# Bounded in-flight indirect DMAs on the Pool queue for the token scatter and the expert-row gather, with the graph-combine slot loop unrolled in Python

A Trainium2 kernel in raw Bass, reviewed for correctness before it was run.

## The reference

~~~python
import numpy as np
import jax
import jax.numpy as jnp
def _softmax(x, axis=-1):
    return jax.nn.softmax(x, axis=axis)
def _gelu(x):
    return jax.nn.gelu(x, approximate=True)
def _silu(x):
    return jax.nn.silu(x)
def _sigmoid(x):
    return jax.nn.sigmoid(x)
def _layernorm(x, axis=-1, eps=1e-05):
    m = jnp.mean(x, axis=axis, keepdims=True)
    v = jnp.var(x, axis=axis, keepdims=True)
    return (x - m) / jnp.sqrt(v + eps)
def _scatter_add(tgt, idx, src, axis=0):
    return tgt.at[idx].add(src)
def _segment_sum(src, seg, n):
    return jax.ops.segment_sum(src, seg, n)
kernel_name = 'mk_adj_ffn_d2_adj_r2_27ba50'
def setup_inputs(seed: int=0):
    np.random.seed(seed)
    _w = jnp.asarray
    def _rec_inputs():
        import jax
        import jax.numpy as jnp
        _gk = jax.random.key(seed)
        x = -0.000929 + 1 * jax.random.normal(jax.random.fold_in(_gk, 1), (64, 128, 128), jnp.float32)
        _a = jax.random.bernoulli(jax.random.fold_in(_gk, 2), 0.125, (128, 128))
        _a = jnp.logical_or(_a, jnp.eye(128, dtype=bool))
        adj = _a.astype(jnp.int32)
        return (x, adj)
    x, adj = _rec_inputs()
    def _L0_gnn_setup():
        import jax, jax.numpy as jnp
        import numpy as np
        ALPHA = 0.2
        EPS = 1e-06
        key = jax.random.key(seed)
        ks = jax.random.split(key, 8)
        B, N, D, H = (2, 1024, 128, 8)
        dh = D // H
        x = jax.random.normal(ks[0], (B, N, D), dtype=jnp.float32)
        adj = jax.random.randint(ks[1], (N, N), 0, 2, dtype=jnp.int32)
        adj = jnp.maximum(adj, jnp.eye(N, dtype=jnp.int32))
        p = jax.random.uniform(ks[2], (B, N, N), dtype=jnp.float32)
        prior = p / jnp.sum(p, axis=-1, keepdims=True)
        W = jax.random.normal(ks[3], (H, D, dh), dtype=jnp.float32) * (1.0 / np.sqrt(D))
        a_src = jax.random.normal(ks[4], (H, dh), dtype=jnp.float32) * (1.0 / np.sqrt(dh))
        a_dst = jax.random.normal(ks[5], (H, dh), dtype=jnp.float32) * (1.0 / np.sqrt(dh))
        beta_tilde = jnp.ones((), dtype=jnp.float32)
        W_out = jax.random.normal(ks[6], (D, D), dtype=jnp.float32) * (1.0 / np.sqrt(D))
        return {'x': x, 'adj': adj, 'prior': prior, 'W': W, 'a_src': a_src, 'a_dst': a_dst, 'beta_tilde': beta_tilde, 'W_out': W_out}
    _L0_gnn_all = _L0_gnn_setup()
    _L0_gnn_in = {k: v for k, v in _L0_gnn_all.items() if k in ('W', 'a_src', 'a_dst', 'beta_tilde', 'W_out')}
    del _L0_gnn_all
    def _L0_ffn_setup():
        import jax, jax.numpy as jnp
        import numpy as np
        B, S, D, F, E, K = (8, 1024, 128, 512, 8, 2)
        key = jax.random.key(seed)
        ks = jax.random.split(key, 10)
        s = 0.02
        return {'x': jax.random.normal(ks[0], (B, S, D), dtype=jnp.float32), 'Wr': jax.random.normal(ks[1], (D, E), dtype=jnp.float32) * s, 'W1s': jax.random.normal(ks[2], (D, F), dtype=jnp.float32) * s, 'b1s': jnp.zeros((F,), dtype=jnp.float32), 'W2s': jax.random.normal(ks[3], (F, D), dtype=jnp.float32) * s, 'b2s': jnp.zeros((D,), dtype=jnp.float32), 'W1p': jax.random.normal(ks[4], (E, D, F), dtype=jnp.float32) * s, 'b1p': jnp.zeros((E, F), dtype=jnp.float32), 'W2p': jax.random.normal(ks[5], (E, F, D), dtype=jnp.float32) * s, 'b2p': jnp.zeros((E, D), dtype=jnp.float32)}
    _L0_ffn_all = _L0_ffn_setup()
    _L0_ffn_in = {k: v for k, v in _L0_ffn_all.items() if k in ('Wr', 'W1s', 'b1s', 'W2s', 'b2s', 'W1p', 'b1p', 'W2p', 'b2p')}
    del _L0_ffn_all
    def _L1_gnn_setup():
        import jax, jax.numpy as jnp
        import numpy as np
        ALPHA = 0.2
        NEG_INF = -9000000000000000.0
        def _gat(inp, adj_mask, W, a):
            h = jnp.matmul(inp, W)
            F_ = h.shape[-1]
            f1 = jnp.matmul(h, a[:F_, 0])
            f2 = jnp.matmul(h, a[F_:, 0])
            e = jax.nn.leaky_relu(f1[:, :, None] + f2[:, None, :], ALPHA)
            if adj_mask is not None:
                e = jnp.where(adj_mask[None, :, :] > 0, e, NEG_INF)
            att = jax.nn.softmax(e, axis=2)
            h_prime = jnp.einsum('bij,bjf->bif', att, h)
            return jax.nn.elu(h_prime)
        key = jax.random.key(seed)
        ks = jax.random.split(key, 10)
        B, N, Fin, H, O = (16, 512, 128, 256, 128)
        def xavier(k, shape):
            fan_in, fan_out = (shape[0], shape[-1])
            bound = 1.414 * np.sqrt(6.0 / (fan_in + fan_out))
            return jax.random.uniform(k, shape, jnp.float32, -bound, bound)
        return {'x': jax.random.normal(ks[0], (B, N, Fin), jnp.float32), 'adj': jax.random.randint(ks[1], (N, N), 0, 2, jnp.int32), 'mlp1_w': xavier(ks[2], (Fin, H)), 'mlp1_b': jnp.zeros((H,), jnp.float32), 'mlp2_w': xavier(ks[3], (H, O)), 'mlp2_b': jnp.zeros((O,), jnp.float32), 'W_fc': xavier(ks[4], (H, H)), 'a_fc': xavier(ks[5], (2 * H, 1)), 'W_hand': xavier(ks[6], (O, O)), 'a_hand': xavier(ks[7], (2 * O, 1))}
    _L1_gnn_all = _L1_gnn_setup()
    _L1_gnn_in = {k: v for k, v in _L1_gnn_all.items() if k in ('mlp1_w', 'mlp1_b', 'mlp2_w', 'mlp2_b', 'W_fc', 'a_fc', 'W_hand', 'a_hand')}
    del _L1_gnn_all
    def _L1_ffn_setup():
        import jax, jax.numpy as jnp
        import numpy as np
        B, S, D = (8, 2048, 128)
        H = 4 * D
        CAPACITY = 0.5
        key = jax.random.key(seed)
        ks = jax.random.split(key, 6)
        x = jax.random.normal(ks[0], (B, S, D), dtype=jnp.float32)
        attention_mask = jnp.zeros((B, 1, 1, S), dtype=jnp.float32)
        wr = jax.random.normal(ks[1], (D, 1), dtype=jnp.float32) * 0.02
        br = jnp.zeros((1,), dtype=jnp.float32)
        w1 = jax.random.normal(ks[2], (D, H), dtype=jnp.float32) * 0.02
        b1 = jnp.zeros((H,), dtype=jnp.float32)
        w2 = jax.random.normal(ks[3], (H, D), dtype=jnp.float32) * 0.02
        b2 = jnp.zeros((D,), dtype=jnp.float32)
        return {'x': x, 'attention_mask': attention_mask, 'wr': wr, 'br': br, 'w1': w1, 'b1': b1, 'w2': w2, 'b2': b2}
    _L1_ffn_all = _L1_ffn_setup()
    _L1_ffn_in = {k: v for k, v in _L1_ffn_all.items() if k in ('attention_mask', 'wr', 'br', 'w1', 'b1', 'w2', 'b2')}
    del _L1_ffn_all
    return {'x': x, 'adj': adj, 'L0_gnn_W': _L0_gnn_in['W'], 'L0_gnn_a_src': _L0_gnn_in['a_src'], 'L0_gnn_a_dst': _L0_gnn_in['a_dst'], 'L0_gnn_beta_tilde': _L0_gnn_in['beta_tilde'], 'L0_gnn_W_out': _L0_gnn_in['W_out'], 'L0_ffn_Wr': _L0_ffn_in['Wr'], 'L0_ffn_W1s': _L0_ffn_in['W1s'], 'L0_ffn_b1s': _L0_ffn_in['b1s'], 'L0_ffn_W2s': _L0_ffn_in['W2s'], 'L0_ffn_b2s': _L0_ffn_in['b2s'], 'L0_ffn_W1p': _L0_ffn_in['W1p'], 'L0_ffn_b1p': _L0_ffn_in['b1p'], 'L0_ffn_W2p': _L0_ffn_in['W2p'], 'L0_ffn_b2p': _L0_ffn_in['b2p'], 'L1_gnn_mlp1_w': _L1_gnn_in['mlp1_w'], 'L1_gnn_mlp1_b': _L1_gnn_in['mlp1_b'], 'L1_gnn_mlp2_w': _L1_gnn_in['mlp2_w'], 'L1_gnn_mlp2_b': _L1_gnn_in['mlp2_b'], 'L1_gnn_W_fc': _L1_gnn_in['W_fc'], 'L1_gnn_a_fc': _L1_gnn_in['a_fc'], 'L1_gnn_W_hand': _L1_gnn_in['W_hand'], 'L1_gnn_a_hand': _L1_gnn_in['a_hand'], 'L1_ffn_attention_mask': _L1_ffn_in['attention_mask'], 'L1_ffn_wr': _L1_ffn_in['wr'], 'L1_ffn_br': _L1_ffn_in['br'], 'L1_ffn_w1': _L1_ffn_in['w1'], 'L1_ffn_b1': _L1_ffn_in['b1'], 'L1_ffn_w2': _L1_ffn_in['w2'], 'L1_ffn_b2': _L1_ffn_in['b2']}
def reference(x, adj, L0_gnn_W, L0_gnn_a_src, L0_gnn_a_dst, L0_gnn_beta_tilde, L0_gnn_W_out, L0_ffn_Wr, L0_ffn_W1s, L0_ffn_b1s, L0_ffn_W2s, L0_ffn_b2s, L0_ffn_W1p, L0_ffn_b1p, L0_ffn_W2p, L0_ffn_b2p, L1_gnn_mlp1_w, L1_gnn_mlp1_b, L1_gnn_mlp2_w, L1_gnn_mlp2_b, L1_gnn_W_fc, L1_gnn_a_fc, L1_gnn_W_hand, L1_gnn_a_hand, L1_ffn_attention_mask, L1_ffn_wr, L1_ffn_br, L1_ffn_w1, L1_ffn_b1, L1_ffn_w2, L1_ffn_b2):
    import jax
    import jax.numpy as jnp
    def _L0_gnn_ref(x, adj, prior, W, a_src, a_dst, beta_tilde, W_out):
        import jax, jax.numpy as jnp
        import numpy as np
        ALPHA = 0.2
        EPS = 1e-06
        B, N, D = x.shape
        x_proj = jnp.einsum('bnd,hdf->bhnf', x, W)
        e_src = jnp.einsum('bhnf,hf->bhn', x_proj, a_src)
        e_dst = jnp.einsum('bhnf,hf->bhn', x_proj, a_dst)
        e = jax.nn.leaky_relu(e_src[..., :, None] + e_dst[..., None, :], ALPHA)
        beta = jax.nn.softplus(beta_tilde)
        e = e + (beta * jnp.log(prior + EPS))[:, None, :, :]
        neg_inf = jnp.finfo(e.dtype).min
        e = jnp.where(adj[None, None, :, :] > 0, e, neg_inf)
        attn = jax.nn.softmax(e, axis=-1)
        h = jnp.einsum('bhij,bhjf->bhif', attn, x_proj)
        h = h.transpose(0, 2, 1, 3).reshape(B, N, D)
        return h @ W_out.T
    def _L0_ffn_ref(x, Wr, W1s, b1s, W2s, b2s, W1p, b1p, W2p, b2p):
        import jax, jax.numpy as jnp
        import numpy as np
        B, S, D, F, E, K = (8, 1024, 128, 512, 8, 2)
        gelu = lambda t: jax.nn.gelu(t, approximate=False)
        shared = gelu(x @ W1s + b1s) @ W2s + b2s
        rw = jax.nn.softmax(x @ Wr, axis=-1)
        topw, topi = jax.lax.top_k(rw, K)
        topw = topw / jnp.sum(topw, axis=-1, keepdims=True)
        mask = jnp.sum(jax.nn.one_hot(topi, E, dtype=topw.dtype) * topw[..., None], axis=-2)
        h = gelu(jnp.einsum('bsd,edf->bsef', x, W1p) + b1p)
        priv = jnp.einsum('bsef,efd->bsed', h, W2p) + b2p
        routed = jnp.einsum('bsed,bse->bsd', priv, mask)
        return shared + routed
    def _L1_gnn_ref(x, adj, mlp1_w, mlp1_b, mlp2_w, mlp2_b, W_fc, a_fc, W_hand, a_hand):
        import jax, jax.numpy as jnp
        import numpy as np
        ALPHA = 0.2
        NEG_INF = -9000000000000000.0
        def _gat(inp, adj_mask, W, a):
            h = jnp.matmul(inp, W)
            F_ = h.shape[-1]
            f1 = jnp.matmul(h, a[:F_, 0])
            f2 = jnp.matmul(h, a[F_:, 0])
            e = jax.nn.leaky_relu(f1[:, :, None] + f2[:, None, :], ALPHA)
            if adj_mask is not None:
                e = jnp.where(adj_mask[None, :, :] > 0, e, NEG_INF)
            att = jax.nn.softmax(e, axis=2)
            h_prime = jnp.einsum('bij,bjf->bif', att, h)
            return jax.nn.elu(h_prime)
        out = jax.nn.relu(jnp.matmul(x, mlp1_w) + mlp1_b)
        residual = out
        out = _gat(jax.nn.relu(out), None, W_fc, a_fc)
        out = jax.nn.elu(out) + residual
        out = jax.nn.relu(jnp.matmul(out, mlp2_w) + mlp2_b)
        residual = out
        out = _gat(jax.nn.relu(out), adj, W_hand, a_hand)
        out = jax.nn.elu(out) + residual
        return jax.nn.relu(out)
    def _L1_ffn_ref(x, attention_mask, wr, br, w1, b1, w2, b2):
        import jax, jax.numpy as jnp
        import numpy as np
        B, S, D = (8, 2048, 128)
        H = 4 * D
        CAPACITY = 0.5
        b, s, d = x.shape
        weights = (jnp.einsum('bsd,do->bso', x, wr) + br)[..., 0]
        k = max(1, int(CAPACITY * s))
        kk = k - 1 if k > 1 else 1
        _, idx = jax.lax.top_k(weights, k)
        sel_idx = idx[:, :kk]
        sel = jnp.take_along_axis(x, sel_idx[:, :, None], axis=1)
        h = jax.nn.gelu(jnp.einsum('bkd,dh->bkh', sel, w1) + b1)
        y = jnp.einsum('bkh,hd->bkd', h, w2) + b2
        w_sel = jnp.take_along_axis(weights, sel_idx, axis=1)
        y = y * w_sel[..., None]
        batch_idx = jnp.arange(b)[:, None]
        processed = jnp.zeros_like(x).at[batch_idx, sel_idx].set(y)
        return processed + x
    x = x + _L0_gnn_ref(_layernorm(x, axis=-1), adj, adj[None], L0_gnn_W, L0_gnn_a_src, L0_gnn_a_dst, L0_gnn_beta_tilde, L0_gnn_W_out)
    x = x + _L0_ffn_ref(_layernorm(x, axis=-1), L0_ffn_Wr, L0_ffn_W1s, L0_ffn_b1s, L0_ffn_W2s, L0_ffn_b2s, L0_ffn_W1p, L0_ffn_b1p, L0_ffn_W2p, L0_ffn_b2p)
    x = x + _L1_gnn_ref(_layernorm(x, axis=-1), adj, L1_gnn_mlp1_w, L1_gnn_mlp1_b, L1_gnn_mlp2_w, L1_gnn_mlp2_b, L1_gnn_W_fc, L1_gnn_a_fc, L1_gnn_W_hand, L1_gnn_a_hand)
    x = x + _L1_ffn_ref(_layernorm(x, axis=-1), L1_ffn_attention_mask, L1_ffn_wr, L1_ffn_br, L1_ffn_w1, L1_ffn_b1, L1_ffn_w2, L1_ffn_b2)
    return x
_drawn_inputs = setup_inputs
def setup_inputs(seed=0):
    import zlib
    import numpy as np
    out = dict(_drawn_inputs(seed))
    spreads = {'L0_ffn_b1s': (0.0, 0.342),
     'L0_ffn_b2s': (0.0, 0.1),
     'L0_ffn_b1p': (0.0, 0.597),
     'L0_ffn_b2p': (0.0, 0.1),
     'L1_gnn_mlp1_b': (0.0, 0.1),
     'L1_gnn_mlp2_b': (0.0, 0.1),
     'L1_ffn_b1': (0.0, 0.8),
     'L1_ffn_b2': (0.0, 0.8)}
    factors = {'L1_ffn_wr': 8.0, 'L1_ffn_w1': 8.0, 'L1_ffn_w2': 8.0}
    for name, (base, spread) in spreads.items():
        noise = np.random.default_rng([zlib.crc32(name.encode()), seed]).standard_normal(out[name].shape)
        drawn = base * np.exp(spread * noise) if base else spread * noise
        out[name] = jnp.asarray(drawn.astype(out[name].dtype))
    for name, factor in factors.items():
        out[name] = (out[name] * factor).astype(out[name].dtype)
    return out
~~~

## The kernel before

This version passed the check below.

Parts that the change does not touch are left out, as marked.

~~~python
from contextlib import ExitStack
import concourse.bass as bass
from concourse import mybir
F32 = mybir.dt.float32
F32R = mybir.dt.float32r
BF16 = mybir.dt.bfloat16
I32 = mybir.dt.int32
ALU = mybir.AluOpType
ACT = mybir.ActivationFunctionType
AX = mybir.AxisListType
P = 128
BATCHES, TOKENS, D = 64, 128, 128
GB = 4
GROUPS = BATCHES // GB
HEADS, DH = 8, 16
HB = GB * HEADS
VW = DH + 1
EXPERTS = 8
LG = 192
EPS_LN = 1e-5
EPS_PRIOR = 1e-6
EXP_LN_TABLES = 6
BIG = 3.0e38
NEG_INF_L1 = -9.0e15
class Buffers:
    pass
def wait(eng, sem, count):
    if isinstance(count, int) and count <= 0:
        return
    eng.wait_ge(sem, count)
def buffer(nc, ctx, name, shape, dt=F32):
    unit = 64 // (2 if dt == BF16 else 4)
    size = 1
    for n in shape[1:]:
        size *= n
    if size % unit == 0:
        return ctx.enter_context(nc.sbuf_tensor(name, shape, dt))
    whole = ctx.enter_context(nc.sbuf_tensor(name, [shape[0], -(-size // unit) * unit], dt))
# ... lines 39 to 57 left out
class PhaseSemaphores:
    def __init__(self, nc, prefix):
        self.nc, self.prefix, self.mine = nc, prefix, []
    def make(self, name):
        self.mine.append(self.nc.alloc_semaphore(name=self.prefix + name))
        return self.mine[-1]
    def clear(self):
        self.nc.clear_and_free_semaphores(self.mine)
        with self.nc.Block():
            pass
def setup_phase(nc, k, a):
    with ExitStack() as ctx:
        def sb(name, shape, dt=F32):
            return buffer(nc, ctx, name, shape, dt)
        def sem(name):
            return ctx.enter_context(nc.semaphore(name))
# ... lines 74 to 90 left out
        tr = ctx.enter_context(nc.psum_tensor("setup_tr", [P, 4, 512], F32))
        with nc.Block() as block:
            @block.sync
            def _(sp):
# ... lines 95 to 206 left out
def head_attention_phase(nc, k, a):
    with ExitStack() as ctx:
        def sb(name, shape, dt=F32):
            return buffer(nc, ctx, name, shape, dt)
        def ps(name, shape):
            return ctx.enter_context(nc.psum_tensor(name, shape, F32))
# ... lines 213 to 258 left out
        def dve_x_stats(dve, g, p):
            if isinstance(g, int):
                if g == 6:
                    for quarter in range(2, 4):
                        dve.wait_ge(k.x_loaded[quarter], 16)
                elif g % 4 == 0 and g < 6:
                    dve.wait_ge(k.x_loaded[g // 4], 16)
            for b in range(GB):
# ... lines 267 to 445 left out
        def pe_w_transpose(pe, g, p):
            wait(pe, s["hn_ok"], (g + 1) * GB)
            wait(pe, s["xT_ok"], min(g + 4, GROUPS) if isinstance(g, int) else g + 4)
            wait(pe, s["rT_ok"], g - 1)
            for b in range(GB):
# ... lines 451 to 491 left out
        def pe_l_transpose(pe, g):
            wait(pe, s["xT_ok"], min(g + 6, GROUPS) if isinstance(g, int) else g + 6)
            wait(pe, s["hT_ok"], g + 1)
            wait(pe, s["xr_ok"], g + 1)
# ... lines 496 to 508 left out
        def pe_l_logits(pe, g):
            if isinstance(g, int) and g == 0:
                pe.wait_ge(k.late_loaded, 16 * k.late_loads)
            wait(pe, s["lg_ok"], g)
            wait(pe, s["pk_ok"], min(g + 5, GROUPS) if isinstance(g, int) else g + 5)
            wait(pe, s["rT_ok"], g + 1)
            for b in range(GB):
# ... lines 516 to 630 left out
        def pool_slot(pool, g, p, on):
# ... lines 632 to 644 left out
            if on["z"]:
                pool_z_post(pool, g, p, 2)
        def slots(slot, eng):
            def on(g):
                def runs(group):
# ... lines 650 to 652 left out
            everything = on(3)
            first, last = 4, GROUPS - 4
            for g in range(-2, first):
                slot(eng, g, g % 2, on(g))
            with eng.Fori(first // 2, last // 2) as i:
                for p in range(2):
                    slot(eng, i * 2 + p, p, everything)
            for g in range(last, GROUPS + 3):
                slot(eng, g, g % 2, on(g))
        with nc.Block() as block:
            @block.sync
            def _(sp):
# ... lines 665 to 713 left out
def persistent(nc, ctx):
# ... lines 715 to 729 left out
    k.w_mlp1 = sb("w_mlp1", [P, 256])
    k.w_mlp2 = sb("w_mlp2", [P, 2, D])
    k.fold_a1, k.fold_a2 = sb("fold_a1", [P, 2, 256]), sb("fold_a2", [P, 2, P])
    k.b_mlp1 = sb("b_mlp1", [P, 2])
    k.b_mlp2 = sb("b_mlp2", [P, 1])
    k.w_router = sb("w_router", [P, 8])
    k.w1_shared = sb("w1_shared", [P, 512])
    k.w2_shared = sb("w2_shared", [P, 4, D])
    k.b1_shared = sb("b1_shared", [P, 4])
    k.b2_shared = sb("b2_shared", [P, D])
    k.w1_last = sb("w1_last", [P, 512])
    k.w2_last = sb("w2_last", [P, 4, D])
    k.b1_last = sb("b1_last", [P, 4])
    k.b2_last = sb("b2_last", [P, D])
    k.wr_last = sb("wr_last", [P, 1])
    k.br_last = sb("br_last", [P, 1])
    k.wr_rep = sb("wr_rep", [P, P])
    k.mean_var = sb("mean_var", [P, BATCHES, 2])
    k.slots = sb("slots", [P, 2, BATCHES], I32)
    k.weights = sb("weights", [P, 2, BATCHES])
    k.tile_table = sb("tile_table", [2, 72], I32)
    k.rows_in = nc.dram_tensor("slot_rows_in", [72 * 256, D], F32, kind="Internal").ap()
    k.rows_out = nc.dram_tensor("slot_rows_out", [72 * 256, D], F32, kind="Internal").ap()
    k.slots_zeroed = ctx.enter_context(nc.semaphore("slots_zeroed"))
    k.zero_dmas = 9
    k.expert_dmas = 24
    k.experts_loaded = ctx.enter_context(nc.semaphore("experts_loaded"))
    k.late_loads = 19
    k.late_loaded = ctx.enter_context(nc.semaphore("late_loaded"))
    k.x_loaded = [ctx.enter_context(nc.semaphore(f"x_loaded{q}")) for q in range(4)]
    return k
def add_attention_buffers(nc, ctx, k):
    def sb(name, shape, dt=F32):
        return buffer(nc, ctx, name, shape, dt)
    k.diag32, k.zeros = sb("diag32", [P, 32]), sb("zeros", [P, 2048])
    k.sel_s, k.sel_d = sb("sel_s", [P, HB, P], BF16), sb("sel_d", [P, HB, P], BF16)
    k.mT, k.neg_mT, k.neg_uT = sb("mT", [P, P], BF16), sb("neg_mT", [P, P], BF16), sb("neg_uT", [P, P])
    k.w_heads, k.w_outT = sb("w_heads", [P, D + 32]), sb("w_outT", [P, D])
    k.v17 = [sb(f"v17_{p}", [P, HB, VW]) for p in range(2)]
def add_token_buffers(nc, ctx, k):
    def sb(name, shape, dt=F32):
        return buffer(nc, ctx, name, shape, dt)
    k.xn, k.xnT = sb("xn_all", [P, BATCHES, D]), sb("xnT_all", [P, BATCHES, P])
    k.logits = sb("logits", [P, BATCHES, EXPERTS])
def add_expert_buffers(nc, ctx, k):
    k.w2_experts = buffer(nc, ctx, "w2_experts", [P, EXPERTS, 512])
    k.expert_rows = nc.dram_tensor("expert_rows", [EXPERTS, P, FETCHED], F32, kind="Internal").ap()
    k.b_experts = buffer(nc, ctx, "b_experts", [P, EXPERTS, 4 + 128])
    k.expert = [buffer(nc, ctx, f"expert{q}", [P, 512 + 4 + 128]) for q in range(6)]
    k.expert_in = [ctx.enter_context(nc.semaphore(f"expert_in{q}")) for q in range(6)]
F, FC = 512, 4
TOPK = 2
TILE, TILE_BITS = 256, 8
TILES = -(-(TOPK * BATCHES * TOKENS // TILE + EXPERTS - 1) // 2) * 2
SLOTS = TILES * TILE
AHEAD = 6
MAX_TILES_OF_ONE = BATCHES * TOKENS // TILE
FETCHED = F + FC + D
CHUNK = 8
EARLY = 24
CHUNKS = BATCHES // CHUNK
FAR = 1000.0
def expert_of(eng, k, t):
    return eng.value_load(k.tile_table[0:1, bass.ds(t, 1)], min_val=0, max_val=EXPERTS - 1)
def fetch_expert(sp, k, t, q):
    e = expert_of(sp, k, t)
    sp.dma_start(k.expert[q][:], k.expert_rows[bass.ds(e, 1)].rearrange("o p n -> p (o n)")).then_inc(k.expert_in[q], 16)
def experts_phase(nc, k, a):
    with ExitStack() as ctx:
        def sb(name, shape, dt=F32):
            return buffer(nc, ctx, name, shape, dt)
        def ps(name, shape):
            return ctx.enter_context(nc.psum_tensor(name, shape, F32))
        def sem(name):
            return ctx.enter_context(nc.semaphore(name))
        BE = [P, BATCHES, EXPERTS]
        OV = [P, EXPERTS, MAX_TILES_OF_ONE]
        PE_ = [P, TOPK * BATCHES, EXPERTS]
        J = MAX_TILES_OF_ONE
        JE = [J, EXPERTS, EXPERTS]
        logits, scratch = k.logits, sb("r_scratch", [P, 2, BATCHES * EXPERTS])
        cand, left = (scratch[:, n].rearrange("p (b e) -> p b e", e=EXPERTS) for n in range(2))
        first, second, both = sb("r_first", BE), sb("r_second", BE), sb("r_both", BE, BF16)
        top = sb("r_top", [P, 2, BATCHES])
        which = sb("r_which", [P, 2, BATCHES])
        em8 = sb("r_em8", [P, EXPERTS])
        k256 = sb("r_k256", [P, MAX_TILES_OF_ONE])
        j_of, j_end = sb("r_j_of", [P, 1]), sb("r_j_end", [P, 1])
        tile_far = sb("r_tile_far", [P, TILES])
        tri_b, ones_b = sb("r_tri_b", [P, P], BF16), sb("r_ones_b", [P, P], BF16)
        tot_b, tot_bf = sb("r_tot_b", [BATCHES, EXPERTS]), sb("r_tot_bf", [BATCHES, EXPERTS], BF16)
        prefix_rhs = sb("r_prefix_rhs", [BATCHES, BATCHES, EXPERTS], BF16)
        total = sb("r_total", [P, EXPERTS])
        over = sb("r_over", OV)
        n_tiles = sb("r_n_tiles", [P, EXPERTS])
        rank, row_j = sb("r_rank", [P, TOPK, BATCHES]), sb("r_row_j", [P, TOPK, BATCHES])
        rank_i = sb("r_rank_i", [P, TOPK, BATCHES], I32)
        places = scratch[:].rearrange("p t (b e) -> p (t b) e", e=EXPERTS)
        slot_f = sb("r_slot_f", [P, 2, BATCHES])
        valid, lower = sb("r_valid", [J, EXPERTS]), sb("r_lower", [J, EXPERTS])
        ahead_of, in_row = sb("r_ahead_of", JE), sb("r_in_row", [J, EXPERTS])
        row_at, place, marked = sb("r_row_at", [J, 1]), sb("r_place", [J, EXPERTS]), sb("r_marked", [J, EXPERTS])
        filled, later = sb("r_filled", [J, EXPERTS]), sb("r_later", [J, CHUNKS - 1, EXPERTS])
        needs = sb("r_needs", [J, EXPERTS])
        payload = sb("r_payload", [J, EXPERTS, 2], BF16)
        is_tile = sb("r_is_tile", [J, EXPERTS, TILES], BF16)
        pool_fence = sb("r_pool_fence", [P, CHUNKS])
        s_hT = [sb(f"s_hT{p}", [P, FC, GB * P]) for p in range(2)]
        fold_p1 = scratch[:].rearrange("p t (c n) -> p c t n", c=2)
        fold_p2 = first[:].rearrange("p b e -> p (b e)")[:, 0:2 * P].rearrange("p (t n) -> p t n", t=2)
        fold_1, fold_2 = sb("s_fold_1", [P, 2, 2]), sb("s_fold_2", [P, 2])
        H = TILE // P
        U = AHEAD
# ... lines 843 to 857 left out
        rows_kept = sem("m_rows_kept")
        scattered = [sem(f"m_scattered{p}") for p in range(2)]
        x_in = [sem(f"m_x_in{q}") for q in range(U)]
        out = [sem(f"m_out{q}") for q in range(U)]
        READ_PREFIX = 15
# ... lines 863 to 871 left out
        def pe_prefix(pe):
# ... lines 873 to 875 left out
            pe.matmul(counts[:, 128:128 + (CHUNKS - 1) * EXPERTS].rearrange("p (c e) -> p c e", e=EXPERTS),
                      ones_b[0:BATCHES, :], prefix_rhs[:, CHUNK:BATCHES:CHUNK, :], start=True, stop=False,
                      skip_group_check=True)
            pe.matmul(counts[:, 64:64 + EXPERTS], ones_b[0:BATCHES, :], tot_bf[:], start=False, stop=True,
# ... lines 880 to 913 left out
        def sp_load(sp, t):
# ... lines 915 to 917 left out
            if t < EARLY:
                after = sp.value_load(k.tile_table[1:2, t:t + 1], min_val=0, max_val=CHUNKS - 1)
                sp.wait_ge(s["arrived"], after + 1)
            elif t == EARLY:
                sp.wait_ge(s["arrived"], CHUNKS)
            sp.dma_start(xt[q], rows_of(k.rows_in, t)).then_inc(x_in[q], 16)
# ... lines 924 to 1005 left out
            if more > 1:
                dve_w_low(dve, *ahead(i, q, 2))
                dve_xT(dve, *ahead(i, q, 2))
            dve_bias(dve, i, q)
        def act_slot(act, i, q, more):
            if more > 1:
                act_w_high(act, *ahead(i, q, 2))
            if more > 0:
                act_gelu(act, *ahead(i, q, 1))
        def tiles(slot, eng):
            for t in range(TILES):
                slot(eng, t // U, t % U, TILES - 1 - t)
        with nc.Block() as block:
            @block.sync
            def _(sp):
                for e in range(EXPERTS):
                    def load(dst, src):
                        sp.dma_start(dst, src, allow_slow_non_contiguous=True).then_inc(k.experts_loaded, 16)
                    load(k.b_experts[:, e, 0:FC], a["L0_ffn_b1p"][e].rearrange("(c p) -> p c", p=P))
                    load(k.b_experts[:, e, FC:FC + D], a["L0_ffn_b2p"][e].partition_broadcast(P))
                    load(k.w2_experts[:, e, :].rearrange("p (c n) -> p c n", c=FC),
                         a["L0_ffn_W2p"][e].rearrange("(c p) n -> p c n", p=P))
                sp.dma_start(k.expert_rows[:, :, 0:F], a["L0_ffn_W1p"]).then_inc(rows_kept, 16)
                sp.wait_ge(s["table"], 2)
                sp.dma_start(k.expert_rows[:, :, F:FETCHED].rearrange("e p n -> p e n"), k.b_experts[:])\
                    .then_inc(rows_kept, 16)
                sp.wait_ge(rows_kept, 32)
                for t in range(AHEAD):
                    fetch_expert(sp, k, t, t)
                sp.wait_ge(s["sh_ps"], -(-H * U // GB) * FC)
                for t in range(U):
                    sp_load(sp, t)
                for t in range(TILES):
                    if t + U < TILES:
                        sp_load(sp, t + U)
                    sp_store(sp, t)
                for q in range(U):
                    sp.wait_ge(out[q], 16 * (TILES // U))
            @block.gpsimd
            def _(pool):
                pool.iota(em8[:], [[1, EXPERTS]], base=-EXPERTS, channel_multiplier=0,
                          allow_small_or_imprecise_dtypes=True)
                pool.iota(k256[:], [[TILE, MAX_TILES_OF_ONE]], base=0, channel_multiplier=0,
                          allow_small_or_imprecise_dtypes=True)
                pool.iota(j_of[:], [[0, 1]], base=0, channel_multiplier=1, allow_small_or_imprecise_dtypes=True)
                pool.iota(j_end[:], [[0, 1]], base=TILE, channel_multiplier=TILE, allow_small_or_imprecise_dtypes=True)
                pool.iota(tile_far[:], [[1, TILES]], base=-int(FAR), channel_multiplier=0,
                          allow_small_or_imprecise_dtypes=True)
                pool.tensor_copy(tri_b[:], k.tri[:])
                pool.tensor_copy(ones_b[:], k.ones[:]).then_inc(s["iota"], 1)
                pool.wait_ge(k.slots_zeroed, 16 * k.zero_dmas)
                pool.wait_ge(s["slots"], 1)
                for n in range(CHUNKS + 1):
                    if n < CHUNKS:
                        for b in range(n * CHUNK, (n + 1) * CHUNK):
                            for c in range(TOPK):
                                pool.indirect_dma_start(
                                    k.rows_in, bass.IndirectOffsetOnAxis(ap=k.slots[:, c, b:b + 1], axis=0),
                                    k.xn[:, b, :], None).then_inc(scattered[n % 2], 16)
                    if n > 0:
                        pool.wait_ge(scattered[(n - 1) % 2], 16 * TOPK * CHUNK * ((n - 1) // 2 + 1))
                        pool.memset(pool_fence[:, n - 1:n], 0.0).then_inc(s["arrived"], 1)
            @block.scalar
            def _(act):
                for g in range(2):
                    act_shared_gelu(act, g, g)
                for i in range(1, GROUPS // 2 - 1):
                    for p in range(2):
                        act_shared_gelu(act, i * 2 + p, p)
                act_shared_gelu(act, GROUPS - 2, 0)
                for q in range(2):
                    act_w_high(act, 0, q)
                act_shared_gelu(act, GROUPS - 1, 1)
                act_gelu(act, 0, 0)
                tiles(act_slot, act)
            @block.tensor
            def _(pe):
                pe_shared_up(pe, 0)
                pe_shared_up(pe, 1)
                pe_shared_down(pe, 0, 0)
                pe.wait_ge(s["iota"], 1)
                pe_counts(pe)
                pe_shared_up(pe, 2)
                pe_prefix(pe)
                pe_shared_down(pe, 1, 1)
                pe_shared_up(pe, 3)
                pe_shared_down(pe, 2, 0)
                pe_shared_up(pe, 4)
                pe_shared_down(pe, 3, 1)
                pe_table(pe)
                for i in range(2, GROUPS // 2 - 1):
                    for p in range(2):
                        pe_shared_up(pe, i * 2 + p + 1)
                        pe_shared_down(pe, i * 2 + p, p)
                pe_shared_up(pe, GROUPS - 1)
                pe_shared_down(pe, GROUPS - 2, 0)
                pe.wait_ge(k.experts_loaded, 16 * k.expert_dmas)
                pe.wait_ge(s["table"], 2)
                pe_transpose(pe, 0, 0)
                pe_shared_down(pe, GROUPS - 1, 1)
                pe_up(pe, 0, 0)
                pe_transpose(pe, 0, 1)
                tiles(pe_slot, pe)
            @block.vector
            def _(dve):
                n, f = [0], [0]
                def chain(ins):
                    n[0] += 1
                    ins.then_inc(s["d"], 1)
                    dve.wait_ge(s["d"], n[0])
                def fold(ins):
                    f[0] += 1
                    ins.then_inc(s["fold"], 1)
# ... lines 1119 to 1124 left out
                chain(dve.tensor_reduce(which[:, 0], cand, AX.X, ALU.min))
                chain(dve.tensor_tensor(first[:], over_experts(which[:, 0]), e_of, ALU.is_equal))
                chain(dve.scalar_tensor_tensor(left, first[:], -BIG, logits[:], ALU.mult, ALU.add))
                chain(dve.tensor_reduce(top[:, 1], left, AX.X, ALU.max))
                dve.tensor_tensor(k.weights[:, 1], top[:, 1], top[:, 0], ALU.subtract)
# ... lines 1130 to 1132 left out
                chain(dve.tensor_tensor(second[:], over_experts(which[:, 1]), e_of, ALU.is_equal))
                chain(dve.tensor_tensor(both[:], first[:], second[:], ALU.add))
                dve_shared_add(dve, 0, 0)
                dve.wait_ge(s["tot_ps"], 1)
# ... lines 1137 to 1148 left out
                all_before = prefix[:].rearrange("p (b e) -> p b e", b=BATCHES)
                dve.tensor_tensor(first[:], first[:], all_before, ALU.mult)
                chain(dve.tensor_tensor(second[:], second[:], all_before, ALU.mult))
                assert n[0] == READ_PREFIX
                dve.tensor_reduce(rank[:, 0], first[:], AX.X, ALU.add)
                fold(dve.tensor_reduce(rank[:, 1], second[:], AX.X, ALU.add))
                fold(dve.tensor_copy(rank_i[:], rank[:]))
# ... lines 1156 to 1221 left out
W1C = FD + 1
W1S = FD + 4
W2C = D + 1
def combine_graph_phase(nc, k):
    with ExitStack() as ctx:
        def sb(name, shape, dt=F32):
            return buffer(nc, ctx, "g_" + name, shape, dt)
        def ps(name, shape):
            return ctx.enter_context(nc.psum_tensor("g_" + name, shape, F32))
        def sem(name):
            return ctx.enter_context(nc.semaphore("g_" + name))
        G4 = [P, GB, P]
        y_slot = [sb(f"y{c}", [P, BATCHES, D]) for c in range(TOPK)]
        st, fence, lnv = sb("st", [P, GB, 6]), sb("fence", [P, 1]), sb("lnv", [P, GB])
        mv = [sb(f"mv{p}", [P, GB, 2]) for p in range(2)]
        st4, mv4, fence4 = sb("st4", [P, GB, 6]), sb("mv4", [P, GB, 2]), sb("fence4", [P, 1])
        rstd = [sb(f"rstd{p}", [P, GB]) for p in range(2)]
        xn, xT = sb("xn", G4), sb("xT", [P, GB * P])
        r1T = [sb(f"r1T{p}", [P, H1, GB * P]) for p in range(2)]
        h1 = [sb(f"h1{p}", [P, GB, W1S]) for p in range(2)]
        y1, e1, p1, pn1 = sb("sum1", G4), sb("e1", G4), sb("p1", G4), sb("pn1", G4)
        nmax1, den1, rden1 = sb("nmax1", [P, GB]), sb("den1", [P, GB]), sb("rden1", [P, GB])
        p1T = sb("p1T", [P, GB * P])
        v1, w1, t1, u1 = (sb(n, [P, H1, GB * P]) for n in ("v1", "w1", "t1", "u1"))
        r2T = [sb(f"r2T{p}", [P, GB * P]) for p in range(2)]
        h2 = sb("h2", [P, GB, W2C])
        y2, l2, e2, p2 = sb("sum2", G4), sb("l2", G4), sb("e2", G4), sb("p2", G4)
        nmax2, den2 = sb("nmax2", [P, GB]), sb("den2", [P, GB])
        rden2 = [sb(f"rden2{p}", [P, GB]) for p in range(2)]
        p2T = sb("p2T", [P, GB * P])
        q2, v2, w2, t2, s2 = (sb(n, G4) for n in ("q2", "v2", "w2", "t2", "s2"))
        tb = ps("tb", [P, 512])
        mm = ps("mm", [P, H1, 512])
        hh = ps("hh", [P, 2, 512])
        ff = ps("ff", [P, 512])
        rr = ps("rr", [P, 512])
        av = ps("av", [P, 512])
        s = {n: sem(n) for n in (
            "one_in", "comb", "stats", "var", "lnv_done", "rstd_ok", "xn_ok",
            "xT_ps", "xT_ok", "r1_ps", "r1_ok",
            "h1_ps", "h1_ok", "f1_ps", "y1_ok", "l1_ok", "max1_ok", "p1_ok", "rden1_ok", "pn1_ok", "p1T_ps", "p1T_ok",
            "av1_ps", "v1_ok", "v1_cut", "w1_ok", "t1_ok", "u1_ok", "r2_ps", "r2_ok",
            "h2_ps", "h2_ok", "f2_ps", "y2_ok", "l2_ok", "e2_ok", "max2_ok", "p2_ok", "rden2_ok", "p2T_ps", "p2T_ok",
            "r2T_ps", "av2_ps", "q2_ok", "v2_ok", "v2_cut", "w2_ok", "t2_ok", "s2_ok", "x_ok", "stats4", "var4", "kept4")}
        gathered = [sem(f"gathered{p}") for p in range(2)]
        w_exp, w_share = sem("w_exp"), sem("w_share")
        share = sb("share", [P, BATCHES])
        PER_GROUP = 16 * TOPK * GB
        def full(count, g, ahead):
            return count(min(g + ahead, GROUPS - 1) + 1) if isinstance(g, int) else count(g + ahead + 1)
        def batch(ap, g, b):
            return ap[:, bass.ds(g * GB + b, 1), :]
        def pool_gather(pool, g, which):
            for n in which:
                if n == 0:
                    wait(pool, gathered[g % 2], PER_GROUP * (g // 2))
                b, c = g * GB + n // TOPK, n % TOPK
                pool.indirect_dma_start(y_slot[c][:, b, :], None, k.rows_out,
                                        bass.IndirectOffsetOnAxis(ap=k.slots[:, c, b:b + 1], axis=0))\
                    .then_inc(gathered[g % 2], 16)
        def dve_n_combine(dve, g, half, p, c):
            if c == 0:
                wait(dve, gathered[p], (half + 1) * PER_GROUP)
            else:
                wait(dve, s["one_in"], g + 1)
            for b in range(GB):
                ins = dve.scalar_tensor_tensor(batch(k.x, g, b), batch(y_slot[c], g, b),
                                               k.weights[:, c, bass.ds(g * GB + b, 1)], batch(k.x, g, b),
                                               ALU.mult, ALU.add)
            ins.then_inc(s["one_in"] if c == 0 else s["comb"], 1)
        def dve_n_stats(dve, g, p):
            wait(dve, s["comb"], g + 1)
            dve.memset(fence[:], 0.0)
            layer_norm_stats(dve, lambda b: batch(k.x, g, b).rearrange("p o d -> p (o d)"),
                             st, mv[p], fence, s["stats"], g + 1, s["var"])
        def act_n_rstd(act, g, p):
            wait(act, s["var"], g + 1)
            nc.scalar.activation(lnv[:], mv[p][:, :, 1], ACT.Ln, bias=k.eps_ln[:]).then_inc(s["lnv_done"], 1)
            wait(act, s["lnv_done"], g + 1)
            nc.scalar.activation(rstd[p][:], lnv[:], ACT.Exp, scale=-0.5).then_inc(s["rstd_ok"], 1)
        def dve_n_apply(dve, g, p):
            wait(dve, s["xT_ps"], g)
            wait(dve, s["rstd_ok"], g + 1)
            for b in range(GB):
                ins = dve.tensor_scalar(xn[:, b:b + 1, :], batch(k.x, g, b), mv[p][:, b, 0:1],
                                        rstd[p][:, b:b + 1], ALU.subtract, ALU.mult)
            ins.then_inc(s["xn_ok"], 1)
        def pe_a_transpose(pe, g):
            wait(pe, s["xT_ok"], g)
            wait(pe, s["p1T_ok"], g - 1)
            wait(pe, s["xn_ok"], g + 1)
            for b in range(GB):
                ins = pe.transpose(tb[:, b * P:(b + 1) * P], xn[:, b, :], k.ident[:])
            ins.then_inc(s["xT_ps"], 1)
        def act_a_xT(act, g):
            wait(act, s["xT_ps"], g + 1)
            wait(act, s["r1_ps"], g * H1)
            nc.scalar.copy(xT[:], tb[:]).then_inc(s["xT_ok"], 1)
        def pe_a_dense(pe, g):
            wait(pe, s["t1_ok"], g - 1)
            wait(pe, s["r1_ok"], g * H1)
            wait(pe, s["xT_ok"], g + 1)
            for c in range(H1):
                pe.matmul(mm[:, c, :], k.w_mlp1[:, c * P:(c + 1) * P], xT[:], start=True, stop=True)\
                    .then_inc(s["r1_ps"], 1)
        def act_a_r1(act, g, p):
            wait(act, s["u1_ok"], g - 1)
            for c in range(H1):
                wait(act, s["r1_ps"], g * H1 + c + 1)
                nc.scalar.activation(r1T[p][:, c, :], mm[:, c, :], ACT.Relu, bias=k.b_mlp1[:, c:c + 1])\
                    .then_inc(s["r1_ok"], 1)
        def pe_b_h1(pe, g, p):
            wait(pe, s["r1_ok"], (g + 1) * H1)
# ... lines 1335 to 1587 left out
                act_a_xT(act, g + 3)
            if on["d"]:
                act_d_exp(act, g)
            if on["b"]:
                act_b_sum(act, g + 2, p)
            if on["d"]:
                act_d_p2T(act, g)
            if on["b"]:
                act_b_exp(act, g + 2)
            if on["c"]:
                act_c_r2(act, g + 1, q)
            if on["a"]:
                act_a_r1(act, g + 3, q)
            if on["b"]:
                act_b_p1T(act, g + 2)
        def dve_slot(dve, g, half, p, on):
            q = 1 - p
            if on["e"]:
                dve_e_cut(dve, g - 1)
            if on["d"]:
                dve_d_leaky(dve, g)
            if on["c"]:
                dve_c_cut(dve, g + 1)
            if on["a"]:
                dve_n_apply(dve, g + 3, q)
            if on["c"]:
                dve_c_max(dve, g + 1)
            if on["e"]:
                dve_e_out(dve, g - 1)
            if on["b"]:
                dve_b_leaky(dve, g + 2)
            if on["e"]:
                dve_e_add(dve, g - 1)
            if on["d"]:
                dve_d_rden(dve, g, p)
            if on["n"]:
                dve_n_combine(dve, g + 4, half + 2, p, 0)
            if on["b"]:
                dve_b_rden(dve, g + 2)
            if on["n"]:
                dve_n_combine(dve, g + 4, half + 2, p, 1)
            if on["d"]:
                dve_e_quotient(dve, g, p)
            if on["n"]:
                dve_n_stats(dve, g + 4, p)
            if on["e"]:
                dve_e_stats(dve, g - 1)
        def stages(g):
            def runs(group):
                return 0 <= group < GROUPS
            return dict(n=runs(g + 4), a=runs(g + 3), b=runs(g + 2), c=runs(g + 1), d=runs(g), e=runs(g - 1))
        def slots(slot, eng):
            everything = dict(n=True, a=True, b=True, c=True, d=True, e=True)
            first, last = 2, GROUPS - 4
            for g in range(-4, first):
                slot(eng, g, g // 2, g % 2, stages(g))
            with eng.Fori(first // 2, last // 2) as i:
                for p in range(2):
                    slot(eng, i * 2 + p, i, p, everything)
            for g in range(last, GROUPS + 1):
                slot(eng, g, g // 2, g % 2, stages(g))
        with nc.Block() as block:
            @block.vector
            def _(dve):
                dve.wait_ge(w_exp, 1)
                dve.tensor_scalar(share[:], k.weights[:, 1], 1.0, None, ALU.add).then_inc(w_share, 1)
                dve.wait_ge(w_share, 1)
                dve.reciprocal(k.weights[:, 0], share[:]).then_inc(w_share, 1)
                dve.wait_ge(w_share, 2)
                dve.tensor_tensor(k.weights[:, 1], k.weights[:, 1], k.weights[:, 0], ALU.mult).then_inc(w_share, 1)
                dve.wait_ge(w_share, 3)
                slots(dve_slot, dve)
            @block.scalar
            def _(act):
                exp_ln_tables(nc, act)
                nc.scalar.activation(k.weights[:, 1], k.weights[:, 1], ACT.Exp).then_inc(w_exp, 1)
                slots(act_slot, act)
            @block.gpsimd
            def _(pool):
                pool_gather(pool, 0, range(8))
                for g in range(-4, GROUPS):
                    on = stages(g)
                    more = g + 5 < GROUPS
                    if more:
                        pool_gather(pool, g + 5, range(0, 6))
                    if on["c"]:
                        pool_c_residual(pool, g + 1, (g + 1) % 2)
                    if more:
                        pool_gather(pool, g + 5, range(6, 8))
                    if on["b"]:
                        pool_b_scale(pool, g + 2)
            @block.tensor
            def _(pe):
                slots(pe_slot, pe)
def last_ffn_phase(nc, k, out):
    KEPT = max(1, TOKENS // 2) - 1
    FC = 4
    with ExitStack() as ctx:
        def sb(name, shape, dt=F32):
            return buffer(nc, ctx, "f_" + name, shape, dt)
        def ps(name, shape):
            return ctx.enter_context(nc.psum_tensor("f_" + name, shape, F32))
        def sem(name):
            return ctx.enter_context(nc.semaphore("f_" + name))
        G4 = [P, GB, P]
        lnv, rstd = sb("lnv", [P, BATCHES]), sb("rstd", [P, BATCHES])
        shift = sb("shift", [P, BATCHES])
        fence = [sb(f"fence{p}", [P, 1]) for p in range(2)]
        before = sb("before", [P, P])
        xn = [sb(f"xn{p}", G4) for p in range(2)]
        xh, xl = [[sb(f"x{c}{p}", [P, GB * P], F32R) for p in range(2)] for c in "hl"]
        w1h, w1l, wrh, wrl = (sb("w1h", [P, FC * P], F32R), sb("w1l", [P, FC * P], F32R), sb("wrh", [P, P], F32R),
                              sb("wrl", [P, P], F32R))
# ... lines 1701 to 1813 left out
        def runs(g):
            return not isinstance(g, int) or 0 <= g < GROUPS
        def slots(slot, eng):
            for g in range(-3, 4):
                slot(eng, g, g // 2, g % 2)
            with eng.Fori(2, GROUPS // 2 - 2) as i:
                for p in range(2):
                    slot(eng, i * 2 + p, i, p)
            for g in range(GROUPS - 4, GROUPS + 1):
                slot(eng, g, g // 2, g % 2)
        def pe_slot(pe, g, half, p):
            if runs(g + 1):
# ... lines 1826 to 1841 left out
        def dve_slot(dve, g, half, p):
# ... lines 1843 to 1850 left out
            if runs(g + 3):
                dve_sum(dve, g + 3, 1 - p)
        with nc.Block() as block:
            @block.gpsimd
            def _(pool):
                pool.affine_select(out=before[:], in_=k.ones[:], compare_op=ALU.is_gt, fill=0.0, base=0,
                                   pattern=[[-1, P]], channel_multiplier=1).then_inc(s["made"], 1)
                for g in range(2):
                    pool_diagonal(pool, g)
                with pool.Fori(2, GROUPS) as g:
                    pool_diagonal(pool, g)
            @block.scalar
# ... lines 1863 to 1885 left out
            def _(sp):
                for g in range(2):
                    sp_store(sp, g, g)
                with sp.Fori(1, GROUPS // 2) as i:
                    for p in range(2):
                        sp_store(sp, i * 2 + p, p)
                for p in range(2):
                    sp.wait_ge(stored[p], 16 * (GROUPS // 2))
def build(nc, a, out):
    with ExitStack() as whole:
        k = persistent(nc, whole)
        with ExitStack() as tokens:
            add_token_buffers(nc, tokens, k)
            with ExitStack() as buffers:
                add_attention_buffers(nc, buffers, k)
                setup_phase(nc, k, a)
                head_attention_phase(nc, k, a)
            with ExitStack() as buffers:
                add_expert_buffers(nc, buffers, k)
                experts_phase(nc, k, a)
        combine_graph_phase(nc, k)
        last_ffn_phase(nc, k, out)
_INS = ['x', 'adj', 'L0_gnn_W', 'L0_gnn_a_src', 'L0_gnn_a_dst', 'L0_gnn_beta_tilde', 'L0_gnn_W_out', 'L0_ffn_Wr',
# ... lines 1909 to 1912 left out
def kernel(**inputs):
    import numpy as _np
    import concourse.bacc as _bacc
    from concourse import mybir as _mybir
    from concourse.bass_utils import run_bass_kernel_spmd as _run
    nc = _bacc.Bacc("TRN2", target_bir_lowering=False, num_devices=1)
    arrays, args = {}, {}
    for name in _INS:
# ... lines 1921 to 1924 left out
        args[name] = nc.dram_tensor(f"in_{name}_dram", v.shape, _mybir.dt.from_np(v.dtype), kind="ExternalInput").ap()
    out = nc.dram_tensor("out_0_dram", (BATCHES, TOKENS, D), _mybir.dt.float32, kind="ExternalOutput").ap()
# ... lines 1927 to 1930 left out
~~~

## The change

The Pool engine issues many indirect DMAs back to back: 16 scatters per chunk in the experts phase and 8 gathers per group in the combine phase. The change adds `IN_FLIGHT = 2` and makes Pool wait on the existing `scattered` and `gathered` semaphores, so that about two such DMAs are outstanding at a time. The steady-state loop of the combine phase changes from `eng.Fori` to a Python `range`, so its group numbers, waits and addresses become constants. The computed values are meant to stay the same.

~~~diff
--- before.py
+++ after.py
@@ -782,8 +782,9 @@
 TILE, TILE_BITS = 256, 8
 TILES = -(-(TOPK * BATCHES * TOKENS // TILE + EXPERTS - 1) // 2) * 2
 SLOTS = TILES * TILE
 AHEAD = 6
+IN_FLIGHT = 2
 MAX_TILES_OF_ONE = BATCHES * TOKENS // TILE
 FETCHED = F + FC + D
 CHUNK = 8
 EARLY = 24
@@ -1058,8 +1059,12 @@
                 for n in range(CHUNKS + 1):
                     if n < CHUNKS:
                         for b in range(n * CHUNK, (n + 1) * CHUNK):
                             for c in range(TOPK):
+                                m = (b - n * CHUNK) * TOPK + c
+                                if m >= IN_FLIGHT:
+                                    pool.wait_ge(scattered[n % 2],
+                                                 16 * (TOPK * CHUNK * (n // 2) + m - IN_FLIGHT + 1))
                                 pool.indirect_dma_start(
                                     k.rows_in, bass.IndirectOffsetOnAxis(ap=k.slots[:, c, b:b + 1], axis=0),
                                     k.xn[:, b, :], None).then_inc(scattered[n % 2], 16)
                     if n > 0:
@@ -1274,8 +1279,12 @@
         def pool_gather(pool, g, which):
             for n in which:
                 if n == 0:
                     wait(pool, gathered[g % 2], PER_GROUP * (g // 2))
+                elif n < IN_FLIGHT:
+                    wait(pool, gathered[1 - g % 2], PER_GROUP * ((g + 1) // 2))
+                else:
+                    wait(pool, gathered[g % 2], PER_GROUP * (g // 2) + 16 * (n - IN_FLIGHT + 1))
                 b, c = g * GB + n // TOPK, n % TOPK
                 pool.indirect_dma_start(y_slot[c][:, b, :], None, k.rows_out,
                                         bass.IndirectOffsetOnAxis(ap=k.slots[:, c, b:b + 1], axis=0))\
                     .then_inc(gathered[g % 2], 16)
@@ -1640,9 +1649,9 @@
             everything = dict(n=True, a=True, b=True, c=True, d=True, e=True)
             first, last = 2, GROUPS - 4
             for g in range(-4, first):
                 slot(eng, g, g // 2, g % 2, stages(g))
-            with eng.Fori(first // 2, last // 2) as i:
+            for i in range(first // 2, last // 2):
                 for p in range(2):
                     slot(eng, i * 2 + p, i, p, everything)
             for g in range(last, GROUPS + 1):
                 slot(eng, g, g // 2, g % 2, stages(g))
~~~

## The check

The check is the build for the chip, then a run in the instruction-level simulator with its race detector on. The run must end, and the outputs must be finite and agree with the reference within bounds. The ways it can end:

A. it passes
B. a data race: two accesses to the same memory (SBUF, PSUM or DRAM) that nothing orders, a PSUM bank conflict among them
C. a semaphore race: a wait that different increments can meet, or an increment or clear that is not ordered with a wait and can change what the wait sees
D. deadlock or hang: instructions wait on each other for ever, whether the build finds the cycle, the simulator stops, or the run times out
E. NaN or inf turns up in an output or on the way
F. wrong values: finite, but they differ from the reference by more than the check allows
G. a read of memory that was never written or still holds another tile's data, or an access out of bounds
H. the build refuses the kernel: no space, an operand or instruction that the hardware rules do not allow, or a check of the builder such as low-precision accumulation
I. the chip stops the program with an error

## The review, before the run

**Scatter throttle (least trusted).** Within a chunk, `m` runs 0 to 15 and every DMA adds 16 to `scattered[n % 2]`. Before DMA `m >= 2`, Pool waits for `16 * (TOPK * CHUNK * (n // 2) + m - IN_FLIGHT + 1)`, which is `base + 16*(m-1)`. By then `m` DMAs of the chunk have been issued.

Take n=0, m=2. DMAs 0 and 1 are both outstanding, both add to `scattered[0]`, and the wait asks for 16. DMA 0 alone can meet it, so can DMA 1 alone, and so can parts of both.

At m=3 the wait asks for 32 while 48 has been issued, and nothing has established which DMA supplied the first 16. The same holds for every m from 2 to 15 in all 8 chunks.

The Trainium skill's "DMA: Bandwidth & Descriptors" page says up to 16 engines finish a DMA independently. Two DMAs in flight on one semaphore can therefore fill a wait meant for the first, and the page asks for one semaphore per in-flight slot. Issuing both from the Pool queue does not order their completions.

**Gather throttle.**
- n=0 waits for `PER_GROUP * (g // 2)`, which is everything issued so far on that parity, so it is exact.
- n=1 waits on the other parity for `PER_GROUP * ((g + 1) // 2)`. For g=1 that is 128 (group 0); for g=2 it is 128 on the odd semaphore (group 1). This is also exact.
- n>=2 waits for `PER_GROUP * (g // 2) + 16 * (n - IN_FLIGHT + 1)`. For g=0, n=2 that is 16 out of 32 issued, with both DMAs in flight. It is the same ambiguous form.

**How the old code avoided this.** Pool's visible DMA waits asked for everything issued on their semaphore, and `x_in[q]`, `out[q]`, `expert_in[q]`, `x_loaded[q]` are one semaphore per slot. The chunk-end wait `16 * TOPK * CHUNK * ((n - 1) // 2 + 1)` is a full count, and the next chunk of that parity is issued after it. The new waits are Pool's first visible ones on a partial count with two contributors outstanding.

**Does the ambiguity hurt data?** No. The new waits only pace the issue. `arrived` is still incremented after the full-count wait, and `dve_n_combine` still waits for `(half + 1) * PER_GROUP`. `y_slot` has its own bytes for each batch and choice. Stale reads or wrong values are therefore unlikely. A detector that tests whether a wait's increments are determined would object anyway.

**Deadlock.** Every threshold is at most what Pool has already issued: m-1 of m, n-1 of n, or complete earlier groups. The DMAs need nothing further from Pool. Splitting the gather into `range(0, 6)` and `range(6, 8)` keeps the counts: n=6 asks for 80 over base with 96 issued. Safe.

**Chunk boundary.** m=0 and m=1 do not wait for the preceding chunk's tail, so slightly more than two DMAs can be outstanding there. That weakens the bound but not correctness.

**Unrolled loop.** `first=2` and `last=12` give i=1..5 and g=2..11. Every stage is valid there (g+4 <= 15, g-1 >= 1), so `everything` is right. `full()` takes its integer branch, and `min` never clips an index the loop would have used differently. `bass.ds` with Python integers is already exercised by the prologue and epilogue. The order on each engine is unchanged, and the parity passed is still `p`.

**Memory, shapes, numerics.** No buffer, dtype, PSUM bank or arithmetic changes. The code grows by a modest factor and no allocation grows. There is no new uninitialised read.

The main way to pass is a simulator that treats DMAs of the one Pool queue as completing in order. The partial counts would then be determined.

A 0.25, B 0.03, C 0.64, D 0.03, E 0.005, F 0.01, G 0.005, H 0.02, I 0.01

Forecast: C.

## The result

The version failed with a semaphore race.

~~~text
SemaphoreRace: Pool (I-6436) waits for semaphore $144 m_scattered0 >= 16, which can be met by Pool (I-6430) (incremented it to 16) and also by Pool (I-6433) (incremented it to 32): on hardware the wait may pass after either.
~~~

## The repair

A later version passed the same check. Against the failing version:

~~~diff
--- before.py
+++ after.py
@@ -777,19 +777,18 @@
     k.b_experts = buffer(nc, ctx, "b_experts", [P, EXPERTS, 4 + 128])
     k.expert = [buffer(nc, ctx, f"expert{q}", [P, 512 + 4 + 128]) for q in range(6)]
     k.expert_in = [ctx.enter_context(nc.semaphore(f"expert_in{q}")) for q in range(6)]
 F, FC = 512, 4
 TOPK = 2
 TILE, TILE_BITS = 256, 8
 TILES = -(-(TOPK * BATCHES * TOKENS // TILE + EXPERTS - 1) // 2) * 2
 SLOTS = TILES * TILE
 AHEAD = 6
-IN_FLIGHT = 2
 MAX_TILES_OF_ONE = BATCHES * TOKENS // TILE
 FETCHED = F + FC + D
 CHUNK = 8
 EARLY = 24
 CHUNKS = BATCHES // CHUNK
 FAR = 1000.0
 def expert_of(eng, k, t):
     return eng.value_load(k.tile_table[0:1, bass.ds(t, 1)], min_val=0, max_val=EXPERTS - 1)
 def fetch_expert(sp, k, t, q):
@@ -1050,32 +1049,29 @@
                           allow_small_or_imprecise_dtypes=True)
                 pool.iota(j_of[:], [[0, 1]], base=0, channel_multiplier=1, allow_small_or_imprecise_dtypes=True)
                 pool.iota(j_end[:], [[0, 1]], base=TILE, channel_multiplier=TILE, allow_small_or_imprecise_dtypes=True)
                 pool.iota(tile_far[:], [[1, TILES]], base=-int(FAR), channel_multiplier=0,
                           allow_small_or_imprecise_dtypes=True)
                 pool.tensor_copy(tri_b[:], k.tri[:])
                 pool.tensor_copy(ones_b[:], k.ones[:]).then_inc(s["iota"], 1)
                 pool.wait_ge(k.slots_zeroed, 16 * k.zero_dmas)
                 pool.wait_ge(s["slots"], 1)
-                for n in range(CHUNKS + 1):
-                    if n < CHUNKS:
-                        for b in range(n * CHUNK, (n + 1) * CHUNK):
-                            for c in range(TOPK):
-                                m = (b - n * CHUNK) * TOPK + c
-                                if m >= IN_FLIGHT:
-                                    pool.wait_ge(scattered[n % 2],
-                                                 16 * (TOPK * CHUNK * (n // 2) + m - IN_FLIGHT + 1))
-                                pool.indirect_dma_start(
-                                    k.rows_in, bass.IndirectOffsetOnAxis(ap=k.slots[:, c, b:b + 1], axis=0),
-                                    k.xn[:, b, :], None).then_inc(scattered[n % 2], 16)
-                    if n > 0:
-                        pool.wait_ge(scattered[(n - 1) % 2], 16 * TOPK * CHUNK * ((n - 1) // 2 + 1))
-                        pool.memset(pool_fence[:, n - 1:n], 0.0).then_inc(s["arrived"], 1)
+                for n in range(TOPK * BATCHES):
+                    b, c = n // TOPK, n % TOPK
+                    wait(pool, scattered[c], 16 * b)
+                    if c == 0 and b % CHUNK == 1 and b > 1:
+                        pool.memset(pool_fence[:, b // CHUNK - 1:b // CHUNK], 0.0).then_inc(s["arrived"], 1)
+                    pool.indirect_dma_start(
+                        k.rows_in, bass.IndirectOffsetOnAxis(ap=k.slots[:, c, b:b + 1], axis=0),
+                        k.xn[:, b, :], None).then_inc(scattered[c], 16)
+                for c in range(TOPK):
+                    pool.wait_ge(scattered[c], 16 * BATCHES)
+                pool.memset(pool_fence[:, CHUNKS - 1:CHUNKS], 0.0).then_inc(s["arrived"], 1)
             @block.scalar
             def _(act):
                 for g in range(2):
                     act_shared_gelu(act, g, g)
                 for i in range(1, GROUPS // 2 - 1):
                     for p in range(2):
                         act_shared_gelu(act, i * 2 + p, p)
                 act_shared_gelu(act, GROUPS - 2, 0)
                 for q in range(2):
@@ -1262,42 +1258,38 @@
         rr = ps("rr", [P, 512])
         av = ps("av", [P, 512])
         s = {n: sem(n) for n in (
             "one_in", "comb", "stats", "var", "lnv_done", "rstd_ok", "xn_ok",
             "xT_ps", "xT_ok", "r1_ps", "r1_ok",
             "h1_ps", "h1_ok", "f1_ps", "y1_ok", "l1_ok", "max1_ok", "p1_ok", "rden1_ok", "pn1_ok", "p1T_ps", "p1T_ok",
             "av1_ps", "v1_ok", "v1_cut", "w1_ok", "t1_ok", "u1_ok", "r2_ps", "r2_ok",
             "h2_ps", "h2_ok", "f2_ps", "y2_ok", "l2_ok", "e2_ok", "max2_ok", "p2_ok", "rden2_ok", "p2T_ps", "p2T_ok",
             "r2T_ps", "av2_ps", "q2_ok", "v2_ok", "v2_cut", "w2_ok", "t2_ok", "s2_ok", "x_ok", "stats4", "var4", "kept4")}
-        gathered = [sem(f"gathered{p}") for p in range(2)]
+        gathered = [[sem(f"gathered{p}{c}") for c in range(TOPK)] for p in range(2)]
         w_exp, w_share = sem("w_exp"), sem("w_share")
         share = sb("share", [P, BATCHES])
-        PER_GROUP = 16 * TOPK * GB
         def full(count, g, ahead):
             return count(min(g + ahead, GROUPS - 1) + 1) if isinstance(g, int) else count(g + ahead + 1)
         def batch(ap, g, b):
             return ap[:, bass.ds(g * GB + b, 1), :]
         def pool_gather(pool, g, which):
             for n in which:
-                if n == 0:
-                    wait(pool, gathered[g % 2], PER_GROUP * (g // 2))
-                elif n < IN_FLIGHT:
-                    wait(pool, gathered[1 - g % 2], PER_GROUP * ((g + 1) // 2))
+                b, c = g * GB + n // TOPK, n % TOPK
+                if n < TOPK:
+                    wait(pool, gathered[1 - g % 2][c], 16 * GB * ((g + 1) // 2))
                 else:
-                    wait(pool, gathered[g % 2], PER_GROUP * (g // 2) + 16 * (n - IN_FLIGHT + 1))
-                b, c = g * GB + n // TOPK, n % TOPK
+                    wait(pool, gathered[g % 2][c], 16 * (GB * (g // 2) + n // TOPK))
                 pool.indirect_dma_start(y_slot[c][:, b, :], None, k.rows_out,
                                         bass.IndirectOffsetOnAxis(ap=k.slots[:, c, b:b + 1], axis=0))\
-                    .then_inc(gathered[g % 2], 16)
+                    .then_inc(gathered[g % 2][c], 16)
         def dve_n_combine(dve, g, half, p, c):
-            if c == 0:
-                wait(dve, gathered[p], (half + 1) * PER_GROUP)
-            else:
+            wait(dve, gathered[p][c], (half + 1) * 16 * GB)
+            if c == 1:
                 wait(dve, s["one_in"], g + 1)
             for b in range(GB):
                 ins = dve.scalar_tensor_tensor(batch(k.x, g, b), batch(y_slot[c], g, b),
                                                k.weights[:, c, bass.ds(g * GB + b, 1)], batch(k.x, g, b),
                                                ALU.mult, ALU.add)
             ins.then_inc(s["one_in"] if c == 0 else s["comb"], 1)
         def dve_n_stats(dve, g, p):
             wait(dve, s["comb"], g + 1)
             dve.memset(fence[:], 0.0)
~~~

## Which parts matter

Each of these was run through the same check:

- only the part of the repair at lines 1059 to 1072 (from `for n in range(CHUNKS + 1):`) of the failing version: failed with a semaphore race ("SemaphoreRace: Pool (I-16599) waits for semaphore $211 g_gathered0 >= 16, which can be met by Pool (I-16593) (incremented it to 16) and also by Pool (I-16596) (incremented it to 32): on hardware the wait may pass after either.")
- the repair without its part at lines 786 to 786 (from `IN_FLIGHT = 2`) of the failing version: passed the check

## Why

**The fault.** Two DMAs are outstanding on one semaphore, and a wait asks for the count that a single one of them supplies. In the scatter, every DMA of a chunk adds 16 to `scattered[n % 2]`. The wait in front of DMA `m` asks for

`16 * (TOPK * CHUNK * (n // 2) + m - IN_FLIGHT + 1)`

With `IN_FLIGHT = 2` this is 16 × (m − 1) above the base, while 16 × m has been issued.

**The message, counted out.** A threshold of 16 on `scattered[0]` occurs only at n = 0, m = 2: 16 × (0 + 2 − 2 + 1) = 16. Pool has then issued the DMAs m = 0 and m = 1 with no wait between them. In the simulated run the first raised the semaphore to 16 and the second to 32. The message names those increments as I-6430 and I-6433. Either can supply the 16 on hardware, so passing the wait does not say which transfer landed. The later waits, up to m = 15 in each chunk, have the same form; the run stopped at the first.

**The same fault in the gather.** The `else` branch of `pool_gather` asks for `PER_GROUP * (g // 2) + 16 * (n - IN_FLIGHT + 1)`. At g = 0, n = 2 that is 16, with 32 issued by n = 0 and n = 1. The run with only the scatter part of the repair failed exactly there: `g_gathered0 >= 16`, met by increments to 16 and to 32. Both sites therefore need repair. The gather part alone was not run, but it leaves the reported scatter wait unchanged.

**What removes it.**
- Scatter: `wait(pool, scattered[c], 16 * b)` precedes each DMA that increments `scattered[c]`. Exactly b such DMAs were issued before it, so the wait asks for everything issued. At most one DMA per `c` is outstanding, two in all.
- Gather: `gathered[p][c]` does the same for each parity and choice. For `n >= TOPK` the threshold is 16 × (GB × (g // 2) + n // TOPK), all that was issued on that semaphore. For `n < TOPK` the wait covers every earlier group of the other parity.
- `dve_n_combine` follows the split: it waits for `(half + 1) * 16 * GB` on `gathered[p][c]`, now for both choices.

**The `arrived` signal still means a whole chunk.** At b = 8j + 1, c = 0, the wait just passed covers choice 0 up to batch 8j. The preceding trip waited for `scattered[1] >= 16 * 8j`, which covers choice 1 up to batch 8j − 1. So chunk j − 1 has landed before its `memset`. Trips j = 1 to 7 give seven increments, and the closing full wait gives the eighth.

**Cure or silence.** It is a cure. Each wait now identifies which DMAs have finished, and the bound of two outstanding DMAs is real. It also holds across chunk boundaries, where the failing version let m = 0 and m = 1 through with no wait.

**What has nothing to do with it.** Removing the `IN_FLIGHT = 2` line is irrelevant: the repair without that part passed. The change from `eng.Fori` to `for i in range(first // 2, last // 2)` is untouched by the repair and passes.

**Not settled.** No run shows which of the partial waits after the first at each site would be reported on its own. No run shows a hardware effect of the loose bound.

## On a chip

Probably no wrong data: by the code shown, the ambiguous waits only pace the issue, while `arrived` and `dve_n_combine` still sit behind full counts. What could fail on a chip is the bound itself: the Trainium skill's "DMA: Bandwidth & Descriptors" page says engines of one DMA finish independently and that two DMAs in flight can together fill a count, so more than two could be incomplete at once. Whether that would hurt anything is shown nowhere.

## The review in hindsight

The review was right, in both the letter and the place. The deciding step was to put numbers into the first trip: "Take n=0, m=2. DMAs 0 and 1 are both outstanding, both add to `scattered[0]`, and the wait asks for 16." That is the wait, the threshold and the pair of increments in the tool's message.

It then tested the gather in the same way: "For g=0, n=2 that is 16 out of 32 issued". The run with only the scatter part repaired failed at that wait.

Two other steps held up. It separated the gather's exact waits (n = 0 and n = 1) from the partial ones. It also asked whether data depended on the partial waits, found that it did not, and still kept the forecast on a semaphore race, since the ambiguity of a wait does not depend on stale data. The unrolled loop was cleared correctly: the passing version keeps it.

## What to carry to other kernels

When a change throttles asynchronous DMAs, compare each wait's threshold with the total issued on that semaphore when the wait runs. If the threshold is smaller and two contributors are outstanding, the wait does not say which one finished, even when both come from one queue. To keep N in flight, use N semaphores with one DMA outstanding on each, as the Trainium skill's "DMA: Bandwidth & Descriptors" page advises, and wait for the full count. Look for every copy of the pattern: here the scatter and the gather each failed for the same reason.
